# A change to a kernel

A Trainium2 kernel in Tile. Each change is traced through the code before it is run; then its result is given, and at the end why.

## The inputs

The reference program's inputs, by name, type and shape:

~~~text
x: float32 [2, 1024, 256]
ctx_1024: float32 [2, 77, 256]
L0_attn_Wq: float32 [256, 1024]
L0_attn_Wk: float32 [256, 1024]
L0_attn_Wv: float32 [256, 1024]
L0_attn_Wo: float32 [1024, 256]
L0_attn_W_feat: float32 [64, 128]
L0_xattn_Wq: float32 [256, 256]
L0_xattn_Wk: float32 [256, 256]
L0_xattn_Wv: float32 [256, 256]
L0_xattn_lambda_q1: float32 [8]
L0_xattn_lambda_q2: float32 [8]
L0_xattn_lambda_k1: float32 [8]
L0_xattn_lambda_k2: float32 [8]
L0_ffn_gate_w: float32 [16, 256]
L0_ffn_e_bias: float32 [16]
L0_ffn_gate_proj: float32 [16, 128, 256]
L0_ffn_up_proj: float32 [16, 128, 256]
L0_ffn_down_proj: float32 [16, 256, 128]
L0_ffn_shared_gate_w: float32 [128, 256]
L0_ffn_shared_up_w: float32 [128, 256]
L0_ffn_shared_down_w: float32 [256, 128]
~~~

## The kernel

This version passes the check below. Parts that the changes do not touch are left out, as marked.

~~~python
import math
from contextlib import ExitStack
import concourse.bass as bass
import concourse.tile as tile
from concourse import mybir
from concourse.bass import ts
from concourse.masks import make_identity
from concourse._compat import with_exitstack
FP = mybir.dt.float32
FR = mybir.dt.float32r
BF = mybir.dt.bfloat16
HP = mybir.dt.float16
I32 = mybir.dt.int32
U32 = mybir.dt.uint32
AF = mybir.ActivationFunctionType
ALU = mybir.AluOpType
# ... lines 17 to 27 stand in the diff
QP = 2
EPS_DEN = 1e-6
NCTX = 77
XH, XHALF, XDH = 16, 8, 16
LAMBDA_INIT = 0.8
NSTK, SR, SH = 8, 32, 4
VCH = -(-XH // 2 * NCTX // P)
VLAST = XH // 2 * NCTX - (VCH - 1) * P
XU = 2
# ... lines 37 to 48 stand in the diff
def halves(h):
    return slice(h * HD, (h + 1) * HD), slice((1 - h) * HD, (2 - h) * HD)
@with_exitstack
def decoder_layer(
    ctx: ExitStack,
    tc: tile.TileContext,
    x, xT, ctxT,
    a_wq, a_wk, a_wv, a_wo, a_wf,
    x_wqT, x_wkT, x_wvT, lq1, lq2, lk1, lk2,
    gate_wT, e_bias, guT, downT, sgT, suT, sdT,
    tables,
    out,
):
    nc = tc.nc
    PSUM = bass.MemoryType.PSUM
    const = ctx.enter_context(tc.tile_pool(name="const", bufs=1))
    psum = ctx.enter_context(tc.tile_pool(name="psum", bufs=2, space=PSUM))
# ... lines 66 to 79 stand in the diff
    nc.gpsimd.memset(causal, 1.0)
    nc.gpsimd.affine_select(
        out=causal, in_=causal, pattern=[[1, P]], compare_op=ALU.is_ge,
        fill=0.0, base=0, channel_multiplier=-1,
    )
    lnf = const.tile([P, 1], FP, name="lnf")
    nc.gpsimd.memset(lnf, -0.5 * math.log(NF))
    mhalf = const.tile([P, NT], FP, name="mhalf")
    nc.gpsimd.memset(mhalf, -0.5)
    before = const.tile([P, NE, NE], FP, name="before")
    nc.gpsimd.memset(before, 1.0)
    nc.gpsimd.affine_select(
        out=before, in_=before, pattern=[[1, NE], [-1, NE]], compare_op=ALU.is_gt,
        fill=0.0, base=0, channel_multiplier=0,
    )
    tab = const.tile([P, NTAB], FP, name="tab")
    nc.sync.dma_start(out=tab, in_=tables)
    own = tab[:, 0:SH]
    vown = tab[:, SH : SH + VCH * VHD].rearrange("p (c h) -> p c h", h=VHD)
    at = SH + VCH * VHD
# ... lines 100 to 111 left out
    bias = const.tile([P, NE], FP, name="bias")
# ... lines 113 to 127 left out
    def layernorm(xb, n, who):
        mv = stats.tile([P, n, 2], FP, tag=f"mv{who}", name="mv")
        for t in range(n):
            st = stats.tile([P, 6], FP, tag=f"st{who}", name="st")
            nc.vector.bn_stats(st, xb[:, t, :])
            nc.vector.bn_aggr(mv[:, t, :], st)
        ve = stats.tile([P, n], FP, tag=f"ve{who}", name="ve")
        nc.vector.tensor_scalar(ve, mv[:, :, 1], LN_EPS, None, ALU.add)
        rstd = stats.tile([P, n], FP, tag=f"rstd{who}", name="rstd")
        nc.gpsimd.tensor_tensor(rstd, ve, mhalf[:, 0:n], ALU.pow)
        shift = stats.tile([P, n], FP, tag=f"shift{who}", name="shift")
        nc.vector.scalar_tensor_tensor(
            shift, mv[:, :, 0], -1.0, rstd, ALU.mult, ALU.mult
        )
        for t in range(n):
            nc.scalar.activation(
                xb[:, t, :], xb[:, t, :], AF.Identity,
                scale=rstd[:, t : t + 1], bias=shift[:, t : t + 1],
            )
    stats = ctx.enter_context(tc.tile_pool(name="st", bufs=2))
    w2 = ctx.enter_context(tc.tile_pool(name="w2", bufs=1))
    pb = ctx.enter_context(tc.tile_pool(name="pb", bufs=2))
    dram = ctx.enter_context(
        tc.tile_pool(name="dram", bufs=1, space=bass.MemoryType.DRAM)
    )
    p1 = ExitStack()
# ... lines 154 to 159 stand in the diff
    wf = []
    for h in range(2):
        mine, other = halves(h)
        w = w1.tile([P, NF], FP, name=f"wf{h}")
# ... lines 164 to 197 stand in the diff
                mm3(pv[:, cc, :], [
                    ((xTb[0][:, kc, ts(c, P)], xTb[1][:, kc, ts(c, P)]),
                     (wvh[0][:, kc, :], wvh[1][:, kc, :])) for kc in range(KC)
                ])
            nc.scalar.copy(
# ... lines 203 to 260 stand in the diff
                    else:
                        nc.vector.tensor_tensor(Sn, pS, S, ALU.add)
                    state[pr] = Sn
                for h in range(2):
                    nc.tensor.matmul(
                        pn[:, cc, h, :], ats[h][:, c, :], vx[:, c, 2 * hp + h, :],
                        start=True, stop=(S is None),
                    )
                    if S is not None:
                        nc.tensor.matmul(
                            pn[:, cc, h, :], qps[h][:, ts(c, P)], S[:, h, :],
                            start=False, stop=True,
                        )
            den = stats.tile([P, 2, 2], FP, tag="den", name="den")
            nc.vector.tensor_scalar(den, pn[:, :, :, HD], EPS_DEN, None, ALU.add)
            rec = stats.tile([P, 2, 2], FP, tag="rec", name="rec")
            nc.vector.reciprocal(rec, den)
            nc.vector.tensor_tensor(
                y[:, ts(c2, 2), :].rearrange("p c (h d) -> p c h d", h=2),
                pn[:, :, :, 0:HD],
                bc(rec.unsqueeze(3), [P, 2, 2, HD]),
# ... lines 282 to 300 stand in the diff
                mm3(po[:, tt, :], [
                    ((yTh[:, hp, ts(t, P)], yTl[:, hp, ts(t, P)]),
                     (woh[0][:, hp, :], woh[1][:, hp, :]))
                    for hp in range(QP)
                ])
            nc.vector.tensor_tensor(
# ... lines 307 to 313 stand in the diff
        def first_part(i, pr):
            if pr == 0:
                made["x"] = load_xT(i)
                load_x(i)
            wqk = [
                load_w(w, ALL, ts(pr, P), [P, KC, P], f"w{nm}", f"w{nm}{pr}", 2)
# ... lines 320 to 360 stand in the diff
    def load2(src, n, name):
        t = w2.tile([P, KC, n], FP, name=name)
        nc.sync.dma_start(out=t, in_=src.rearrange("(kc p) n -> p kc n", p=P))
        return t
    def cross_weights():
        xwq = w2.tile([P, KC, D], FP, name="xwq")
        nc.sync.dma_start(out=xwq, in_=x_wqT.rearrange("(kc p) n -> p kc n", p=P))
        lprod = w2.tile([P, 2, XHALF], FP, name="lprod")
        nc.vector.tensor_tensor(lprod, lam4[:, 0:2, :], lam4[:, 2:4, :], ALU.mult)
        lsum = w2.tile([P, 2], FP, name="lsum")
        nc.vector.tensor_reduce(lsum, lprod, AX.X, ALU.add)
        lexp = w2.tile([P, 2], FP, name="lexp")
        nc.scalar.activation(lexp, lsum, AF.Exp)
        nlam = w2.tile([P, 1], FP, name="nlam")
        nc.vector.tensor_scalar(
            nlam, lexp[:, 1:2], lexp[:, 0:1], LAMBDA_INIT, ALU.subtract, ALU.subtract
        )
        return xwq, nlam
    def context(b):
        cT = pb.tile([P, KC, NCTX], FP, tag="cT", name="cT", bufs=1)
# ... lines 381 to 386 stand in the diff
            for kc in range(KC):
                nc.tensor.matmul(
# ... lines 389 to 394 stand in the diff
        nc.sync.dma_start(
            out=kdr.rearrange("s g p n -> p (s g) n"),
            in_=kq.rearrange("p s g n -> p (s g) n"),
        )
        kst = pb.tile([P, NSTK, NCTX], FP, tag="e", name="kst")
        for j in range(4):
            nc.sync.dma_start(
                out=kst[ts(j, SR), :, :],
                in_=kdr[j % 2].rearrange("g (m r) n -> r (g m) n", r=SR),
            )
        kd = w2.tile([P, NSTK, SH, NCTX], FR, tag="kd", name=f"kd{b}")
        for s in range(NSTK):
            nc.gpsimd.tensor_tensor(
                kd[:, s], bc(kst[:, s, :].unsqueeze(1), [P, SH, NCTX]),
                bc(own.unsqueeze(2), [P, SH, NCTX]), ALU.mult,
# ... lines 410 to 413 left out
        for kc in range(KC):
# ... lines 415 to 417 left out
        vc = pb.tile([NCTX, D], FP, tag="t2", name="vc")
# ... lines 419 to 433 left out
            out=vf[0:VLAST, :, VCH - 1, :], in_=vdr[:, n:, :].rearrange("g p d -> p g d")
        )
        vbd = w2.tile([P, 2, VCH, VHD, XDH], FP, tag="vbd", name=f"vbd{b}")
        for g in range(2):
            for p, c in ((P, slice(0, VCH - 1)), (VLAST, slice(VCH - 1, VCH))):
                nn = c.stop - c.start
                nc.vector.tensor_tensor(
                    vbd[0:p, g, c],
                    bc(vf[0:p, g, c, :].unsqueeze(2), [p, nn, VHD, XDH]),
# ... lines 443 to 449 stand in the diff
        for kc in range(KC):
            for t in range(XU):
                nc.tensor.transpose(pt[:, kc, t, :], xb[:, t, ts(kc, P)], ident)
        nc.scalar.copy(xT_, pt.rearrange("p k t n -> p k (t n)"))
        return xT_
    def mm(out, terms):
# ... lines 456 to 468 stand in the diff
        nc.sync.dma_start(
            out=qdr.rearrange("s g p n -> p (s g) n"),
            in_=qx.rearrange("p s g n -> p (s g) n"),
        )
        qst = pb.tile([P, NSTK, n], FR, tag="qst", name="qst", bufs=2)
        for j in range(4):
            nc.gpsimd.dma_start(
                out=qst[ts(j, SR), :, :],
# ... lines 477 to 498 stand in the diff
        r2 = r.rearrange("p (h s) -> p h s", s=2)
        c = stats.tile([P, XH // 2], FP, tag="xc", name="xc")
        nc.vector.scalar_tensor_tensor(
            c, r2[:, :, 1], nlam, den.rearrange("p (h s) -> p h s", s=2)[:, :, 0],
            ALU.mult, ALU.mult,
        )
        e2 = e.rearrange("p (h s) n -> p h s n", s=2)
        d = pb.tile([P, XH // 2, NCTX], FP, tag="d", name="d")
        n = XH // 4
        for h in range(n):
            nc.vector.scalar_tensor_tensor(
                d[:, h, :], e2[:, h, 1, :], c[:, h : h + 1], e2[:, h, 0, :],
                ALU.mult, ALU.add,
            )
        nc.gpsimd.tensor_tensor(
            d[:, n:], e2[:, n:, 1, :], bc(c[:, n:].unsqueeze(2), [P, XH // 2 - n, NCTX]),
            ALU.mult,
        )
        nc.gpsimd.tensor_tensor(d[:, n:], d[:, n:], e2[:, n:, 0, :], ALU.add)
        return d.rearrange("p h n -> p (h n)"), r2[:, :, 0]
    def cross_out(i, t, g, d, r, vbd):
        parts = []
        for c0, c1 in ((0, 4), (4, VCH)):
            pd = ps([P, 4, P], "pd")
            dT = pb.tile([P, 4, P], FP, tag="t2", name="dT")
            rows = P if c1 < VCH else VLAST
# ... lines 525 to 530 left out
        po = ps([P, XH // 2 * XDH], "pxo")
        for c, rows, dTc in parts:
# ... lines 533 to 544 left out
        xb = xs[i][:, t, ts(g, XH // 2 * XDH)]
        nc.vector.tensor_tensor(xb, o.rearrange("p h d -> p (h d)"), xb, ALU.add)
    def moe_weights(pool):
# ... lines 548 to 550 left out
        for kc in range(KC):
            nc.sync.dma_start(out=sh[:, kc, 0:INTER], in_=sgT[ts(kc, P), :])
            nc.sync.dma_start(out=sh[:, kc, INTER:D], in_=suT[ts(kc, P), :])
        nc.sync.dma_start(out=sh[:, KC, :], in_=sdT)
        return gw, sh
    def rank(val, n, tag):
        other = bc(val.unsqueeze(2), [P, XU, n, n])
        mine = bc(val.unsqueeze(3), [P, XU, n, n])
        eq = pb.tile([P, XU, n, n], FP, tag="t2", name="eq")
        gt = pb.tile([P, XU, n, n], FP, tag="t2", name="gt")
        nc.vector.tensor_tensor(eq, other, mine, ALU.is_equal)
        nc.vector.tensor_tensor(
            eq, eq, bc(before[:, 0:n, 0:n].unsqueeze(1), [P, XU, n, n]), ALU.mult
        )
        nc.vector.tensor_tensor(gt, other, mine, ALU.is_gt)
        nc.vector.tensor_tensor(gt, gt, eq, ALU.add)
        rk = stats.tile([P, XU, n], FP, tag=tag, name=tag)
        nc.vector.tensor_reduce(rk, gt, AX.X, ALU.add)
# ... lines 569 to 575 stand in the diff
            nc.sync.dma_start(
                out=batch["x2"][ts(at // XU, XU * P), :].rearrange("(t p) d -> p t d", p=P),
                in_=xb,
            )
            x2 = transposed(xb, "x2")
            pl = ps([P, XU, NE], "pl")
            for t in range(XU):
                mm(pl[:, t, :], [(x2[:, kc, ts(t, P)], gw[:, kc, :]) for kc in range(KC)])
            made["x2"], made["pl"] = x2, pl
        def ranks():
            pl = made["pl"]
            sc = stats.tile([P, XU, NE], FP, tag="sc", name="sc")
            nc.scalar.activation(sc, pl, AF.Exp, scale=-1.0)
            nc.vector.tensor_scalar(sc, sc, 1.0, None, ALU.add)
            nc.vector.reciprocal(sc, sc)
            v = stats.tile([P, XU, NE], FP, tag="v", name="v")
            nc.vector.tensor_tensor(v, sc, bc(bias.unsqueeze(1), [P, XU, NE]), ALU.add)
            NTG = XU * NG
            vp = v.rearrange("p t (g a b) -> p (t g) a b", g=NG, b=2)
            mm = stats.tile([P, NTG, 2, 2], FP, tag="mm", name="mm")
# ... lines 596 to 631 left out
        def shared_expert():
            x2 = made["x2"]
            n = XU * P
            pg = ps([P, 2, n], "pgs")
            for g in range(2):
                mm(pg[:, g, :], [(shared[:, kc, ts(g, P)], x2[:, kc, :])
                                 for kc in range(KC)])
            hid = gated(pg[:, 0, :], pg[:, 1, :], pb, "s", [P, n])
            po = ps([P, XU, D], "pso")
            for t in range(XU):
                mm(po[:, t, :], [(hid[:, ts(t, P)], shared[:, KC, :])])
            nc.vector.scalar_tensor_tensor(xb, po, 0.5, xb, ALU.mult, ALU.add)
        return [logits, shared_expert, ranks]
    def gated(g, u, pool, tag, shape, bufs=1):
        th = pool.tile(shape, FP, tag=f"{tag}th", name=f"{tag}th", bufs=bufs)
        nc.scalar.activation(th, g, AF.Tanh, scale=0.5)
        nc.vector.scalar_tensor_tensor(th, th, 1.0, g, ALU.add, ALU.mult)
# ... lines 649 to 658 stand in the diff
            "rank": pb.tile([P, n, NE], FP, tag=f"brank{b}", name="brank", bufs=1),
            "sel": pb.tile([P, n, NE], BF, tag=f"bsel{b}", name="bsel", bufs=1),
        }
    def dispatch(batch):
        sel, erk = batch["sel"], batch["rank"]
        n, slots = batch["n"], batch["slots"]
        pc = ps([P, n + 1, NE], "pc")
        nc.tensor.matmul(
            pc[:, 0:n, :], tri, sel, start=True, stop=False, skip_group_check=True
# ... lines 668 to 678 left out
        cmp = pb.tile([P, NE, n], FP, tag="t2", name="dcmp")
# ... lines 680 to 683 left out
        nt = stats.tile([P, NE], FP, tag="nt", name="nt")
        nc.vector.tensor_reduce(nt, cmp, AX.X, ALU.add)
        bf = pb.tile([P, NE, NE], FP, tag="t2", name="dbf")
        nc.vector.tensor_tensor(
            bf, before, bc(nt.unsqueeze(1), [P, NE, NE]), ALU.mult
        )
        t0 = stats.tile([P, NE], FP, tag="t0", name="t0")
        nc.vector.tensor_reduce(t0, bf, AX.X, ALU.add)
        t1 = stats.tile([P, NE], FP, tag="t1", name="t1")
        nc.vector.tensor_tensor(t1, t0, nt, ALU.add)
        ec = pb.tile([1, slots, NE], FP, tag="e", name="dec")
        nc.vector.tensor_tensor(
            ec, bc(t1[0:1].unsqueeze(1), [1, slots, NE]),
            bc(col[0:1, 0:slots].unsqueeze(2), [1, slots, NE]), ALU.is_le,
        )
        ef = stats.tile([1, slots], FP, tag="ef", name="ef")
# ... lines 700 to 706 stand in the diff
        nc.vector.tensor_scalar(t0, t0, float(P), None, ALU.mult)
        nc.vector.tensor_tensor(
            pos, pc[:, 0:n, :], bc(t0.unsqueeze(1), [P, n, NE]), ALU.add
        )
        oh = pb.tile([P, n, NE], FP, tag="doh", name="doh", bufs=1)
        pw = pb.tile([P, n, NE], FP, tag="dpw", name="dpw", bufs=1)
        slot = pb.tile([P, TOP_K, n], FP, tag="dslot", name="dslot", bufs=1)
        wk = pb.tile([P, TOP_K, n], FP, tag="dwk", name="dwk")
        for k in range(TOP_K):
            nc.vector.tensor_scalar(oh, erk, float(k), None, ALU.is_equal)
            for src, dst in ((pos, slot), (batch["w"], wk)):
                nc.vector.tensor_tensor(pw, oh, src, ALU.mult)
                nc.vector.tensor_reduce(dst[:, k, :], pw, AX.X, ALU.add)
        batch["wk"] = wk
        si = pb.tile([P, TOP_K, n], I32, tag="dsi", name="dsi")
# ... lines 722 to 731 left out
        pt = ps([P, slots], "ptok")
        for k in range(TOP_K):
            for t0_ in range(0, n, NT):
# ... lines 735 to 741 left out
                nc.vector.tensor_tensor(
                    om, bc(col[:, 0:slots].unsqueeze(1), [P, NT, slots]),
                    bc(sf[:, k, tt].unsqueeze(2), [P, NT, slots]), ALU.is_equal,
                )
                nc.gpsimd.tensor_tensor(
                    om, om, bc(tok[:, tt].unsqueeze(2), [P, NT, slots]), ALU.mult
                )
                for t in range(NT):
                    nc.tensor.matmul(
                        pt, oj[:, t, :], om[:, t, :],
                        start=(k + t0_ + t == 0),
                        stop=(k == TOP_K - 1 and t0_ + t == n - 1),
                    )
        ti = pb.tile([P, slots], I32, tag="dti", name="dti")
        nc.vector.tensor_copy(ti, pt)
# ... lines 757 to 765 stand in the diff
                nc.gpsimd.indirect_dma_start(
                    out=yk, out_offset=None, in_=batch["y"],
                    in_offset=bass.IndirectOffsetOnAxis(
                        ap=batch["slot"].bitcast(U32)[:, k, t : t + 1], axis=0
                    ),
                )
                nc.vector.scalar_tensor_tensor(
                    xb[:, 0, :], yk, batch["wk"][:, k, t : t + 1], xb[:, 0, :],
# ... lines 774 to 792 stand in the diff
            lag = 1
            for n in range(20):
                for j, u in enumerate(unit):
                    if n >= j * lag and next(u, None) is not None:
                        yield
        def stages(u):
            weigh(u, 0)
            yield True
            for n in range(1, 1 + 2 * XU):
                weigh(u, n)
                if len(waiting[u]) > 1:
                    waiting[u].pop(0)()
                yield True
            waiting[u].pop(0)()
            yield True
# ... lines 808 to 817 stand in the diff
                nc.gpsimd.indirect_dma_start(
                    out=xg[:, j, :], out_offset=None, in_=batch["x2"],
                    in_offset=bass.IndirectOffsetOnAxis(
                        ap=batch["token"].bitcast(U32)[:, 2 * s + j : 2 * s + j + 1],
                        axis=0,
                    ),
                )
            xgs[s] = xg
        def turn(s):
            xg = xgs.pop(s)
            px = ps([P, 2, KC, P], "pxg")
            for j in range(2):
                for kc in range(KC):
# ... lines 831 to 870 stand in the diff
                out=batch["y"][ts(s, 2 * P), :].rearrange("(j p) d -> p j d", p=P), in_=y
# ... lines 872 to 885 stand in the diff
            dispatch(groups[b])
            moe.append(experts(groups[b]))
            moe.append(combine(groups[b]))
            yield
    def step(work, due):
        while due >= 1 and work:
            if next(work[0], work) is work:
                work.pop(0)
            else:
                due -= 1
        return due if work else 0.0
    made, moe, side = {}, [], []
    main = attention()
    due = 0.0
    for i in range(NBLK):
        if i == 1:
            xwq, nlam = cross_weights()
            gw, shared = moe_weights(w2)
            groups = [new_group(b) for b in range(len(GROUPS))]
# ... lines 905 to 924 stand in the diff
_LAM = [f"L0_xattn_lambda_{s}" for s in ("q1", "q2", "k1", "k2")]
def kernel(**inputs):
    import numpy as np
    import concourse.bacc as bacc
    from concourse.bass_utils import run_bass_kernel_spmd
    a = {k: np.asarray(v) for k, v in inputs.items()}
    x = a["x"].reshape(B * T, D)
    args = {"x": x, "xT": x.T, "ctxT": a["ctx_1024"].transpose(0, 2, 1)}
    for n in _ATTN:
        args[n] = a[n]
    for n in ("Wq", "Wk", "Wv"):
        args[f"L0_xattn_{n}T"] = a[f"L0_xattn_{n}"].T
    for n in _LAM:
        args[n] = a[n].reshape(1, XHALF)
    args["gate_wT"] = a["L0_ffn_gate_w"].T
# ... lines 940 to 958 left out
    for name, v in args.items():
        v = np.ascontiguousarray(v)
        arrays[f"in_{name}"] = v
        aps.append(
            nc.dram_tensor(
# ... lines 964 to 966 left out
    aps.append(nc.dram_tensor("out_0", (B * T, D), FP, kind="ExternalOutput").ap())
# ... lines 968 to 971 left out
~~~

## The check

Each version is built for the chip and then run in the instruction-level simulator with its race detector on. The run must end, and the outputs must be finite and agree with the reference within bounds. A version can fail by a data race, a semaphore race, a deadlock, NaN or inf, wrong values, a read of memory that it has not written, or a refusal by the build. The simulator fills memory that was never written with NaN and refuses most reads of bytes that still belong to an earlier tile. Tile gives a tile its slot at its first write; tiles of one tag take their slots in the order in which the code first writes them, while other ready work may be reordered; a deadlock over slots is found when the kernel is built.

## Change 1, to the kernel above

~~~diff
--- before.py
+++ after.py
@@ -17,11 +17,10 @@
 AX = mybir.AxisListType
 P = 128
 B, T, D = 2, 1024, 256
-ROW = T // P
-SIZES = (4, 4, 4, 2, 2)
-STARTS = [sum(SIZES[:i]) for i in range(len(SIZES))]
-NBLK = len(SIZES)
-NT = max(SIZES)
+BLK = 512
+NBLK = B * T // BLK
+BPB = T // BLK
+NT = BLK // P
 KC = D // P
 H, HD, NF = 16, 64, 128
 NPAIR = H // 2
@@ -37,12 +36,13 @@
 VHD = 3
 NE, INTER = 16, 128
 TOP_K = 4
-GROUPS = ((0, 3), (3, 5))
-TMAX = max(sum(SIZES[a:b]) for a, b in GROUPS)
+GROUPS = ((0, 3), (3, 4))
+TMAX = max((b - a) * NT for a, b in GROUPS)
 NG, EPG = 4, 4
 TOPK_GROUP, SCALING = 2, 2.5
 LN_EPS = 1e-5
 NTAB = SH + VCH * VHD + P + 2 * TMAX
+PER_PAIR, PER_CROSS = 2.5, 2
 FMAX = 3.4028234663852886e38
 def bc(ap, shape):
     return ap.to_broadcast(shape)
@@ -66,14 +66,14 @@
     BANKS = {"pj": 2, "nm": 2, "x": 4}
     PS = {
         "pj": "pv ppq ppk pfqp pfkpT pat pk pxg py",
-        "nm": "pn pS pyT po pgu",
+        "nm": "pn pS pyT po pgu pht",
         "x": "s pkx pvx pt pq pd pxo pl pgs pso pc ptok",
     }
     PS = {n: tag for tag, names in PS.items() for n in names.split()}
     def ps(shape, name):
         tag = PS[name]
         return psum.tile(shape, FP, tag=tag, name=name, bufs=BANKS[tag])
-    xs = [const.tile([P, n, D], FP, name=f"xs{i}") for i, n in enumerate(SIZES)]
+    xs = [const.tile([P, NT, D], FP, name=f"xs{i}") for i in range(NBLK)]
     ident = const.tile([P, P], FP, name="ident")
     make_identity(nc, ident)
     causal = const.tile([P, P], FP, name="causal")
@@ -154,6 +154,8 @@
     w1 = p1.enter_context(tc.tile_pool(name="w1", bufs=1))
     pa = p1.enter_context(tc.tile_pool(name="pa", bufs=2))
     ph = p1.enter_context(tc.tile_pool(name="ph", bufs=3))
+    p2 = ExitStack()
+    pw = p2.enter_context(tc.tile_pool(name="pw", bufs=2))
     wf_raw = w1.tile([P, NF], FP, name="wf_raw")
     nc.sync.dma_start(out=wf_raw[0:HD, :], in_=a_wf)
     nc.sync.dma_start(out=wf_raw[HD:P, :], in_=a_wf)
@@ -164,34 +166,32 @@
         nc.vector.tensor_copy(w[mine, :], wf_raw[mine, :])
         nc.gpsimd.memset(w[other, :], -0.5)
         wf.append(w)
-    def tokens(i):
-        return slice(STARTS[i] * P, (STARTS[i] + SIZES[i]) * P)
     def load_xT(i):
-        n = SIZES[i] * P
-        h = pa.tile([P, KC, n], FR, tag="xTh", name=f"xTh{i}", bufs=1)
-        l = pa.tile([P, KC, n], FR, tag="xTl", name=f"xTl{i}", bufs=1)
+        h = pw.tile([P, KC, BLK], FR, tag="xTh", name=f"xTh{i}", bufs=1)
+        l = pw.tile([P, KC, BLK], FR, tag="xTl", name=f"xTl{i}", bufs=1)
         for kc in range(KC):
-            raw = pa.tile([P, n], FP, tag="raw", name=f"xraw{i}", bufs=2)
-            nc.sync.dma_start(out=raw, in_=xT[ts(kc, P), tokens(i)])
+            raw = pw.tile([P, BLK], FP, tag="raw", name=f"xraw{i}", bufs=2)
+            nc.sync.dma_start(out=raw, in_=xT[ts(kc, P), ts(i, BLK)])
             split(h[:, kc, :], l[:, kc, :], raw)
         return h, l
     def load_x(i):
         nc.sync.dma_start(
-            out=xs[i], in_=x[tokens(i), :].rearrange("(t p) d -> p t d", p=P)
+            out=xs[i], in_=x[ts(i, BLK), :].rearrange("(t p) d -> p t d", p=P)
         )
     def load_w(src, rows, cols, shape, tag, name, bufs):
-        raw = pa.tile(shape, FP, tag="raw", name=f"{name}r", bufs=2)
+        raw = pw.tile(shape, FP, tag="raw", name=f"{name}r", bufs=2)
         nc.sync.dma_start(
             out=raw, in_=src[rows, cols].rearrange("(c p) n -> p c n", p=P)
         )
-        h = pa.tile(shape, FR, tag=f"{tag}h", name=f"{name}h", bufs=bufs)
-        l = pa.tile(shape, FR, tag=f"{tag}l", name=f"{name}l", bufs=bufs)
+        pool = pa if tag == "wo" else pw
+        h = pool.tile(shape, FR, tag=f"{tag}h", name=f"{name}h", bufs=bufs)
+        l = pool.tile(shape, FR, tag=f"{tag}l", name=f"{name}l", bufs=bufs)
         split(h, l, raw)
         return h, l
-    def values(xTb, wvh, nt):
-        vx = pa.tile([P, nt, 2 * QP, HD + 1], FP, tag="vx", name="vx")
+    def values(xTb, wvh):
+        vx = pa.tile([P, NT, 2 * QP, HD + 1], FP, tag="vx", name="vx")
         nc.gpsimd.memset(vx[:, :, :, HD : HD + 1], 1.0)
-        for c2 in range(nt // 2):
+        for c2 in range(NT // 2):
             pv = ps([P, 2, 2 * QP * HD], "pv")
             for cc in range(2):
                 c = 2 * c2 + cc
@@ -203,58 +203,58 @@
                 vx[:, ts(c2, 2), :, 0:HD], pv.rearrange("p c (h d) -> p c h d", d=HD)
             )
         return vx
-    def stacks(xTb, w, nm, n):
-        pp = ps([P, n], f"pp{nm}")
+    def stacks(xTb, w, nm):
+        pp = ps([P, BLK], f"pp{nm}")
         mm3(pp, [((w[0][:, kc, :], w[1][:, kc, :]),
                   (xTb[0][:, kc, :], xTb[1][:, kc, :])) for kc in range(KC)])
         out = []
         for h in range(2):
             mine, other = halves(h)
-            s = pa.tile([P, n], FP, tag="st", name=f"{nm}s{h}", bufs=6)
+            s = pa.tile([P, BLK], FP, tag="st", name=f"{nm}s{h}", bufs=6)
             nc.scalar.copy(s[mine, :], pp[mine, :])
             nc.scalar.activation(s[other, :], pp[mine, :], AF.Square)
             out.append(s)
         return out
-    def feature(s, h, nm, n):
-        pf = ps([P, n], f"pf{nm}")
+    def feature(s, h, nm):
+        pf = ps([P, BLK], f"pf{nm}")
         nc.tensor.matmul(pf, wf[h], s, start=True, stop=True)
-        f = ph.tile([P, n], FP, tag=nm, name=nm, bufs=4 if nm == "qp" else 2)
+        f = ph.tile([P, BLK], FP, tag=nm, name=nm, bufs=4 if nm == "qp" else 2)
         nc.scalar.activation(f, pf, AF.Exp, bias=lnf)
         return f
-    def inside(qp, kpT, last, nt):
-        pat = ps([P, nt, P], "pat")
-        for c in range(nt):
+    def inside(qp, kpT, last):
+        pat = ps([P, NT, P], "pat")
+        for c in range(NT):
             nc.tensor.matmul(
                 pat[:, c, :], kpT[:, ts(c, P)], qp[:, ts(c, P)], start=True, stop=True
             )
-        at = ph.tile([P, nt, P], FP, tag="at", name="at", bufs=2)
+        at = ph.tile([P, NT, P], FP, tag="at", name="at", bufs=2)
         nc.vector.scalar_tensor_tensor(
-            at, pat, FMAX, bc(causal.unsqueeze(1), [P, nt, P]), ALU.min, ALU.mult
-        )
-        n = nt - 1 if last else nt
-        pk = ps([P, nt, NF], "pk")
+            at, pat, FMAX, bc(causal.unsqueeze(1), [P, NT, P]), ALU.min, ALU.mult
+        )
+        n = NT - 1 if last else NT
+        pk = ps([P, NT, NF], "pk")
         for c in range(n):
             nc.tensor.transpose(pk[:, c, :], kpT[:, ts(c, P)], ident)
-        kp = ph.tile([P, nt, NF], FP, tag="kp", name="kp", bufs=2)
+        kp = ph.tile([P, NT, NF], FP, tag="kp", name="kp", bufs=2)
         nc.scalar.copy(kp[:, 0:n, :], pk[:, 0:n, :])
         return at, kp
     state = [None] * NPAIR
-    def outputs(pr, first, last, qps, ats, kps, vx, nt):
+    def outputs(pr, first, last, qps, ats, kps, vx, yTh, yTl):
         hp = pr % QP
-        y = pa.tile([P, nt, 2 * HD], FP, tag="y", name="y", bufs=1)
-        for c2 in range(nt // 2):
+        y = pa.tile([P, NT, 2 * HD], FP, tag="y", name="y", bufs=1)
+        for c2 in range(NT // 2):
             pn = ps([P, 2, 2, HD + 1], "pn")
             for cc in range(2):
                 c = 2 * c2 + cc
                 S = None if first and c == 0 else state[pr]
-                if not (last and c == nt - 1):
+                if not (last and c == NT - 1):
                     pS = ps([P, 2, HD + 1], "pS")
                     for h in range(2):
                         nc.tensor.matmul(
                             pS[:, h, :], kps[h][:, c, :], vx[:, c, 2 * hp + h, :],
                             start=True, stop=True,
                         )
-                    kept = {"tag": f"S{pr}", "bufs": 1} if c == nt - 1 else {"tag": "S"}
+                    kept = {"tag": f"S{pr}", "bufs": 1} if c == NT - 1 else {"tag": "S"}
                     Sn = pa.tile([P, 2, HD + 1], FP, name=f"S{pr}", **kept)
                     if S is None:
                         nc.vector.tensor_copy(Sn, pS)
@@ -282,19 +282,18 @@
                 ALU.mult,
             )
         return y
-    def turned(pr, y, yTh, yTl, nt):
+    def turned(pr, y, yTh, yTl):
         hp = pr % QP
-        pyT = ps([P, nt, P], "pyT")
-        for c in range(nt):
+        pyT = ps([P, NT, P], "pyT")
+        for c in range(NT):
             nc.tensor.transpose(pyT[:, c, :], y[:, c, :], ident)
         pyT = pyT.rearrange("p c t -> p (c t)")
         nc.scalar.copy(yTh[:, hp, :], pyT)
         nc.vector.tensor_tensor(
             yTl[:, hp, :], pyT, yTh[:, hp, :].bitcast(FP), ALU.subtract
         )
-    def projected(i, qt, yTh, yTl):
-        woh = load_w(a_wo, ts(qt, QP * P), ALL, [P, QP, D], "wo", f"wo{qt}", 1)
-        for t2 in range(SIZES[i] // 2):
+    def projected(i, qt, woh, yTh, yTl):
+        for t2 in range(NT // 2):
             po = ps([P, 2, D], "po")
             for tt in range(2):
                 t = 2 * t2 + tt
@@ -307,7 +306,7 @@
                 xs[i][:, ts(t2, 2), :], po, xs[i][:, ts(t2, 2), :], ALU.add
             )
         if qt == NPAIR // QP - 1:
-            layernorm(xs[i], SIZES[i], "a")
+            layernorm(xs[i], NT, "a")
     ALL = slice(0, D)
     def attention():
         made = {}
@@ -320,41 +319,46 @@
                 for w, nm in ((a_wq, "q"), (a_wk, "k"))
             ]
             made["stacks"] = [
-                stacks(made["x"], w, nm, SIZES[i] * P) for w, nm in zip(wqk, ("q", "k"))
+                stacks(made["x"], w, nm) for w, nm in zip(wqk, ("q", "k"))
             ]
             if pr % QP == 0:
                 qt = pr // QP
                 wvh = load_w(
                     a_wv, ALL, ts(qt, QP * P), [P, KC, QP * P], "wv", f"wv{qt}", 1
                 )
-                made["vx"] = values(made["x"], wvh, SIZES[i])
+                made["vx"] = values(made["x"], wvh)
+            else:
+                qt = pr // QP
+                made["wo"] = load_w(
+                    a_wo, ts(qt, QP * P), ALL, [P, QP, D], "wo", f"wo{qt}", 1
+                )
         order = [(i, pr) for i in range(NBLK) for pr in range(NPAIR)]
         first_part(*order[0])
         behind = None
         for n, (i, pr) in enumerate(order):
-            nt = SIZES[i]
-            first = STARTS[i] % ROW == 0
-            last = (STARTS[i] + nt) % ROW == 0
+            first = i % BPB == 0
+            last = i % BPB == BPB - 1
             (qst, kst), vx = made["stacks"], made["vx"]
             feats = [
-                (feature(qst[h], h, "qp", nt * P), feature(kst[h], h, "kpT", nt * P))
-                for h in range(2)
+                (feature(qst[h], h, "qp"), feature(kst[h], h, "kpT")) for h in range(2)
             ]
             if behind is not None:
                 turned(*behind[1])
                 if behind[0] is not None:
                     projected(*behind[0])
-            ats, kps = zip(*[inside(*feats[h], last, nt) for h in range(2)])
+            ats, kps = zip(*[inside(*feats[h], last) for h in range(2)])
             if n + 1 < len(order):
                 first_part(*order[n + 1])
+                if n + 2 == len(order):
+                    yield "loaded"
             if pr % QP == 0:
-                yTh = pa.tile([P, QP, nt * P], FR, tag="yTh", name="yTh", bufs=1)
-                yTl = pa.tile([P, QP, nt * P], FR, tag="yTl", name="yTl", bufs=1)
+                yTh = pa.tile([P, QP, BLK], FR, tag="yTh", name="yTh", bufs=1)
+                yTl = pa.tile([P, QP, BLK], FR, tag="yTl", name="yTl", bufs=1)
             y = outputs(
-                pr, first, last, [f[0] for f in feats], ats, kps, vx, nt
-            )
-            done = (i, pr // QP, yTh, yTl) if pr % QP == QP - 1 else None
-            behind = (done, (pr, y, yTh, yTl, nt))
+                pr, first, last, [f[0] for f in feats], ats, kps, vx, yTh, yTl
+            )
+            done = (i, pr // QP, made["wo"], yTh, yTl) if pr % QP == QP - 1 else None
+            behind = (done, (pr, y, yTh, yTl))
             yield i
         turned(*behind[1])
         projected(*behind[0])
@@ -381,6 +385,7 @@
         nc.sync.dma_start(out=cT, in_=ctxT[b].rearrange("(kc p) n -> p kc n", p=P))
         xwk = pb.tile([P, KC, D], FP, tag="e", name="xwk")
         nc.sync.dma_start(out=xwk, in_=x_wkT.rearrange("(kc p) n -> p kc n", p=P))
+        kx = w2.tile([P, 2, SH, NCTX], FP, tag="kx", name=f"kx{b}")
         kq = pb.tile([P, 2, 2, NCTX], FP, tag="t2", name="kq")
         for g in range(2):
             pk = ps([P, NCTX], "pkx")
@@ -389,6 +394,10 @@
                     pk, xwk[:, kc, ts(g, P)], cT[:, kc, :],
                     start=(kc == 0), stop=(kc == KC - 1),
                 )
+            nc.vector.tensor_tensor(
+                kx[:, g], bc(pk.unsqueeze(1), [P, SH, NCTX]),
+                bc(own.unsqueeze(2), [P, SH, NCTX]), ALU.mult,
+            )
             nc.vector.tensor_copy(kq[:, 0, g, :].bitcast(FR), pk)
             nc.vector.tensor_tensor(kq[:, 1, g, :], pk, kq[:, 0, g, :], ALU.subtract)
         kdr = dram.tile([2, 2, P, NCTX], FP, name=f"kdr{b}")
@@ -443,7 +452,7 @@
                     bc(vown[0:p, c, :].unsqueeze(3), [p, nn, VHD, XDH]),
                     ALU.mult,
                 )
-        return kd, vbd
+        return (kd, kx), vbd
     def transposed(xb, nm):
         xT_ = pb.tile([P, KC, XU * P], FP, tag="xa", name=nm)
         pt = ps([P, KC, XU, P], "pt")
@@ -456,13 +465,17 @@
         for n, (l, r) in enumerate(terms):
             nc.tensor.matmul(out, l, r, start=(n == 0), stop=(n == len(terms) - 1))
     SCALE = 1.0 / math.sqrt(XHALF)
-    def cross_queries(i, u, xwq):
+    def cross_queries(i, u, xwq, direct):
         x1 = transposed(xs[i][:, ts(u, XU), :], "x1")
         n = XU * P
-        qx = pb.tile([P, 2, 2, n], FP, tag="e", name="qx")
         pq = ps([P, 2, n], "pq")
         for g in range(2):
             mm(pq[:, g, :], [(xwq[:, kc, ts(g, P)], x1[:, kc, :]) for kc in range(KC)])
+        if direct:
+            q = pb.tile([P, 2, n], FP, tag="qst", name="q", bufs=2)
+            nc.scalar.copy(q, pq)
+            return q
+        qx = pb.tile([P, 2, 2, n], FP, tag="e", name="qx")
         nc.scalar.copy(qx[:, 0].bitcast(FR), pq)
         nc.vector.tensor_tensor(qx[:, 1], pq, qx[:, 0], ALU.subtract)
         qdr = dram.tile([2, 2, P, n], FP, name=f"qdr{i}{u}")
@@ -477,22 +490,27 @@
                 in_=qdr[j // 2].rearrange("g (m r) n -> r (g m) n", r=SR),
             )
         return qst
-    def cross_weigh(qst, g, kd, nlam):
+    def cross_weigh(qst, g, kd, nlam, direct):
+        def scores(g, m):
+            s = ps([P, SH, NCTX], "s")
+            if direct:
+                rows = ts(m, SR)
+                q, k = qst[rows, g, :], kd[1][rows, g]
+            else:
+                q, k = qst[:, g * NSTK // 2 + m, :], kd[0][:, g * NSTK // 2 + m]
+            nc.tensor.matmul(s, q, k, start=True, stop=True)
+            return s
         e = pb.tile([P, XH, NCTX], FP, tag="e", name="e")
+        den = stats.tile([P, XH], FP, tag="xden", name="xden")
         mx = stats.tile([P, XH], FP, tag="mx", name="mx")
         for m in range(NSTK // 2):
-            s = ps([P, SH, NCTX], "s")
-            nc.tensor.matmul(
-                s, qst[:, g * NSTK // 2 + m, :], kd[:, g * NSTK // 2 + m],
-                start=True, stop=True,
-            )
+            s = scores(g, m)
             hs = ts(m, SH)
             nc.vector.tensor_reduce(mx[:, hs], s, AX.X, ALU.max)
             nc.vector.tensor_tensor(
                 e[:, hs, :], s, bc(mx[:, hs].unsqueeze(2), [P, SH, NCTX]), ALU.subtract
             )
         nc.scalar.activation(e, e, AF.Exp, scale=SCALE)
-        den = stats.tile([P, XH], FP, tag="xden", name="xden")
         nc.vector.tensor_reduce(den, e, AX.X, ALU.add)
         r = stats.tile([P, XH], FP, tag="xr", name="xr", bufs=3)
         nc.vector.reciprocal(r, den)
@@ -569,7 +587,7 @@
         return rk
     def route(i, u, gw, shared, batch):
         xb = xs[i][:, ts(u, XU), :]
-        at = STARTS[i] - batch["tile"] + u * XU
+        at = (i - batch["block"]) * NT + u * XU
         made = {}
         def logits():
             layernorm(xb, XU, "x")
@@ -649,10 +667,10 @@
         nc.vector.tensor_tensor(th, th, u, ALU.mult)
         return th
     def new_group(b):
-        n = sum(SIZES[slice(*GROUPS[b])])
+        n = (GROUPS[b][1] - GROUPS[b][0]) * NT
         slots = n * TOP_K + NE
         return {
-            "tile": STARTS[GROUPS[b][0]], "n": n, "slots": slots,
+            "block": GROUPS[b][0], "n": n, "slots": slots,
             "x2": dram.tile([n * P, D], FP, name=f"x2d{b}"),
             "y": dram.tile([slots * P, D], FP, name=f"yd{b}"),
             "w": pb.tile([P, n, NE], FP, tag=f"bw{b}", name="bw", bufs=1),
@@ -700,7 +718,7 @@
         nc.vector.tensor_reduce(ef, ec, AX.X, ALU.add)
         ei = pb.tile([1, slots], I32, tag="ei", name="ei")
         nc.vector.tensor_scalar(
-            ei, ef, float(NE - 1), None, ALU.min
+            ei, ef, float(NE - 1), float(D), ALU.min, ALU.mult
         )
         batch["expert"] = ei
         pos = pb.tile([P, n, NE], FP, tag="dpos", name="dpos", bufs=1)
@@ -757,9 +775,7 @@
         batch["token"] = ti
     def combine(batch):
         for t in range(batch["n"]):
-            at = batch["tile"] + t
-            i = max(j for j in range(NBLK) if STARTS[j] <= at)
-            ti = at - STARTS[i]
+            i, ti = batch["block"] + t // NT, t % NT
             xb = xs[i][:, ti : ti + 1, :]
             for k in range(TOP_K):
                 yk = pe.tile([P, D], FP, tag="yk", name="yk", bufs=8)
@@ -774,19 +790,21 @@
                     ALU.mult, ALU.add,
                 )
             layernorm(xb, 1, "c")
-            nc.sync.dma_start(out=out[ts(at, P), :], in_=xb[:, 0, :])
+            nc.sync.dma_start(out=out[ts(i * NT + ti, P), :], in_=xb[:, 0, :])
             yield
     def cross(i, ctxb, batch):
         kd, vbd = ctxb
+        tail = i == NBLK - 1
         def weigh(u, n):
             if n == 0:
-                qsts[u] = cross_queries(i, u, xwq)
+                qsts[u] = cross_queries(i, u, xwq, tail)
                 return
             t, g = u * XU + (n - 1) // 2, (n - 1) % 2
-            d, r = cross_weigh(qsts[u][:, :, ts(t % XU, P)], g, kd, nlam)
+            q = qsts[u][:, :, ts(t % XU, P)]
+            d, r = cross_weigh(q, g, kd, nlam, tail)
             waiting[u].append(lambda: cross_out(i, t, g, d, r, vbd))
         def units():
-            unit = [stages(u) for u in range(SIZES[i] // XU)]
+            unit = [stages(u) for u in range(NT // XU)]
             for u in unit:
                 next(u)
                 yield
@@ -808,10 +826,26 @@
             for part in route(i, u, gw, shared, batch):
                 part()
                 yield True
-        qsts, waiting = {}, [[] for _ in range(SIZES[i] // XU)]
+        qsts, waiting = {}, ([], [])
         yield from units()
+    def expert_weights():
+        gu = w3.tile([P, KC, NE, D], FP, name="wgu")
+        dn = w3.tile([P, NE, D], FP, name="wdn")
+        EH = 4
+        for e0 in range(0, NE, EH):
+            es = slice(e0, e0 + EH)
+            for kc in range(KC):
+                nc.sync.dma_start(
+                    out=gu[:, kc, es, :],
+                    in_=guT[es, ts(kc, P), :].rearrange("e p n -> p e n"),
+                )
+            nc.sync.dma_start(
+                out=dn[:, es, :], in_=downT[es, :, :].rearrange("e p n -> p e n")
+            )
+        return gu.rearrange("p c e d -> p c (e d)"), dn.rearrange("p e d -> p (e d)")
     def experts(batch):
-        xgs, xts, hids, gus, dns, regs = {}, {}, {}, {}, {}, {}
+        gu, dn = made["experts"]
+        xgs, xts, hids, regs = {}, {}, {}, {}
         def gather(s):
             xg = pe.tile([P, 2, D], FP, tag="xg", name="xg", bufs=4)
             for j in range(2):
@@ -831,40 +865,33 @@
                     nc.tensor.transpose(px[:, j, kc, :], xg[:, j, ts(kc, P)], ident)
             xts[s] = pe.tile([P, 2, KC, P], FP, tag="xgT", name="xgT", bufs=3)
             nc.scalar.copy(xts[s], px)
-        def load(s):
+        def up(s):
             if s % EL == 0:
                 _, regs[s // EL] = nc.values_load_multi_w_load_instructions(
                     batch["expert"][0:1, 2 * s : 2 * (s + EL)],
-                    engines=[mybir.EngineType.SP], min_val=0, max_val=NE - 1,
+                    engines=[mybir.EngineType.PE], min_val=0, max_val=(NE - 1) * D,
                     skip_runtime_bounds_check_because="clamped where it is computed",
                 )
-            gus[s], dns[s] = [], []
+            xT_ = xts.pop(s)
+            pg = ps([P, 2, 2, INTER], "pgu")
             for j in range(2):
                 r = regs[s // EL][2 * (s % EL) + j]
-                gu = pe.tile([P, KC, D], FP, tag="gu", name="gu", bufs=12)
-                nc.sync.dma_start(
-                    out=gu,
-                    in_=guT[bass.ds(r, 1), :, :].rearrange("e (k p) n -> p (e k) n", p=P),
-                )
-                dn = pe.tile([P, D], FP, tag="dn", name="dn", bufs=12)
-                nc.sync.dma_start(
-                    out=dn, in_=downT[bass.ds(r, 1), :, :].rearrange("e p n -> p (e n)")
-                )
-                gus[s].append(gu)
-                dns[s].append(dn)
-        def up(s):
-            xT_, gu = xts.pop(s), gus.pop(s)
-            pg = ps([P, 2, 2, P], "pgu")
+                mm(pg[:, j].rearrange("p h i -> p (h i)"), [
+                    (xT_[:, j, kc, :], gu[:, kc, bass.ds(r, D)]) for kc in range(KC)
+                ])
+            hids[s] = gated(pg[:, :, 0], pg[:, :, 1], pe, "e", [P, 2, INTER], 2)
+        def over(s):
+            pt = ps([P, 2, P], "pht")
             for j in range(2):
-                for h in range(2):
-                    mm(pg[:, h, j, :], [(gu[j][:, kc, ts(h, INTER)], xT_[:, j, kc, :])
-                                        for kc in range(KC)])
-            hids[s] = gated(pg[:, 0], pg[:, 1], pe, "e", [P, 2, P], 2)
+                nc.tensor.transpose(pt[:, j, :], hids[s][:, j, :], ident)
+            hids[s] = pe.tile([P, 2, P], FP, tag="hT", name="hT", bufs=2)
+            nc.scalar.copy(hids[s], pt)
         def down(s):
-            hid, dn = hids.pop(s), dns.pop(s)
+            hid = hids.pop(s)
             py = ps([P, 2, D], "py")
             for j in range(2):
-                mm(py[:, j, :], [(hid[:, j, :], dn[j])])
+                r = regs[s // EL][2 * (s % EL) + j]
+                mm(py[:, j, :], [(hid[:, j, :], dn[:, bass.ds(r, D)])])
             y = pe.tile([P, 2, D], FP, tag="ey", name="ey", bufs=3)
             nc.scalar.copy(y, py)
             nc.sync.dma_start(
@@ -872,14 +899,14 @@
             )
         EL = 4
         n = batch["slots"] // 2
-        for s in range(n + 4):
-            for stage, ahead in ((load, 0), (gather, 0), (turn, 2), (up, 3), (down, 4)):
+        for s in range(n + 5):
+            for stage, ahead in ((gather, 0), (turn, 2), (up, 3), (over, 4), (down, 5)):
                 if 0 <= s - ahead < n:
                     stage(s - ahead)
             yield
     def behind(i):
-        if STARTS[i] % ROW == 0:
-            made["ctx"] = context(STARTS[i] // ROW)
+        if i % BPB == 0:
+            made["ctx"] = context(i // BPB)
         b = [i < g[1] for g in GROUPS].index(True)
         yield from cross(i, made["ctx"], groups[b])
         if i == GROUPS[b][1] - 1:
@@ -905,20 +932,26 @@
         if i > 0:
             side.append(behind(i - 1))
         for _ in range(NPAIR):
-            next(main)
-            due = step(side, due + 2.5)
+            if next(main) == "loaded":
+                p2.close()
+                w3 = ctx.enter_context(
+                    tc.tile_pool(name="w3", bufs=1, side="right", reuse_waits="tile")
+                )
+                made["experts"] = expert_weights()
+                next(main)
+            due = step(side, due + PER_PAIR)
     next(main, None)
     p1.close()
+    pe = ctx.enter_context(tc.tile_pool(name="pe", bufs=2, reuse_waits="tile"))
     step(side, 100)
-    pe = ctx.enter_context(tc.tile_pool(name="pe", bufs=2))
     side.append(behind(NBLK - 1))
     due = 0.0
     while side:
         step(side, 1)
-        due = step(moe, due + 3)
+        due = step(moe, due + PER_CROSS)
     last, rest = moe[-2:], moe[:-2]
     due = 0.0
-    while last:
+    while last or rest:
         step(last, 1)
         due = step(rest, due + 1)
 _ATTN = ["L0_attn_Wq", "L0_attn_Wk", "L0_attn_Wv", "L0_attn_Wo", "L0_attn_W_feat"]
~~~

### Trace

1. The hunks in order.
   - Constants: `SIZES`/`STARTS` go; `BLK = 512`, `NBLK = 4`, `BPB = 2`, `NT = 4`. `GROUPS = ((0,3),(3,4))`, `TMAX = 12`; `PER_PAIR`, `PER_CROSS`.
   - `PS`: new name `pht` under tag `nm` (2 banks). `xs` uniform.
   - New pool `pw` under `p2`, for `xTh`, `xTl`, `raw` and weights other than `wo`.
   - `values`, `stacks`, `feature`, `inside`, `outputs`, `turned`: uniform shapes.
   - `projected` takes `woh`, loaded in `first_part` for odd `pr`. A `yield "loaded"` is added.
   - `context`: new `kx`, written by DVE from PSUM; returns `(kd, kx)`.
   - `cross_queries`, `cross_weigh`: a `direct` path for the last block.
   - `dispatch`: `ei` is scaled by `D`.
   - `cross`: `tail`. `expert_weights`: resident weights in pool `w3`, right side, `reuse_waits="tile"`.
   - `experts`: registers on PE, matmul operands indexed by register, new `over`.
   - Driver: `p2.close()`, `w3`, `pe` opened earlier, loop to `while last or rest`.

2. Block constants. B·T = 2048, so NBLK = 4, two blocks per batch row. Old sizes 4,4,4,2,2 gave groups of 12 and 4 tiles; new groups are 12 and 4. `TMAX` stays 12 and `NTAB` is unchanged, so `tables` keeps its width. `first = i % 2 == 0` resets the state at blocks 0 and 2, matching T = 1024. Closed.

3. Does the weight `wo` survive to its use? For pair n, the order is feature, `turned`/`projected` of behind, `inside`, `first_part(n+1)`, outputs, then `done` takes `made["wo"]`. At n with pr = 1, `first_part(n)` (run at n-1) loaded `wo0` as pr = 1 is odd. But `first_part(n+1)`, pr = 2, runs before `done`; 2 is even and writes `vx`, not `wo`. So `made["wo"]` is still `wo0`. At n with pr = 2 `projected` reads it, before `first_part(pr = 3)` writes the next `wo` with `bufs=1`. The read precedes the next write in program order. `vx` is captured at the top of the loop before `first_part` replaces it, with two slots. Closed.

4. The "loaded" yield. Order length is 32. The yield occurs inside n = 30, after `first_part(order[31])`, so all `load_w` calls are done. The driver calls `next(main)` eight times per block; for i = 3, trips pr 0 to 5 yield n = 24..29; the trip for n = 30 gets "loaded", does `p2.close()`, then `next(main)` yields i = 3; the last trip yields n = 31. Then `next(main, None)` finishes. Are `pw` tiles used after closing? `made["stacks"]` are in `pa`, `vx` in `pa`, `woh` in `pa`. `made["x"]` is not read again. The inner `made` of `attention` is local. Closed.

5. Stack order of pools: `p2`'s pool opens last after `w1`, `pa`, `ph`, so `p2.close()` releases the top of the left stack. `w2`, `pb` and `dram` opened before. `w3` lies on the right side, permitted to cover the freed `pw` bytes. `p1.close()` then frees `ph`, `pa`, `w1`, and `pe` opens on the left. `reuse_waits="tile"` asks for waits per earlier tile. The keyword's handling is the builder's; no printed line shows it lacking.

6. Space of `w3`: `wgu` is 2·16·256·4 = 32768 bytes; `wdn` 16·256·4 = 16384; together 48 KiB per partition. `pw`: `xTh`, `xTl` 4 KiB each; `raw` 2 slots at max of 512·4 and 256 floats·... : [P,2,128] is 1 KiB, [P,QP,D] 2 KiB, so 4 KiB; `wqh/l`, `wkh/l` with two slots at 1 KiB, 8 KiB; `wv` 2 KiB each of two, or 2·128·4 = 1 KiB each, 2 KiB. About 22 KiB is freed, so w3 needs around 26 KiB beyond it. `kx` adds 2·4·77·4 = 2464 bytes. Does it fit? The live pools: `xs` 16 KiB; `tab` etc. small; `w2`: `xwq` 2 KiB, `kd` 8·4·77·4 = 9856, `vbd` 2·5·3·16·4 = 1920, `gw`/`sh` about 3 KiB. `pb`: `e` two slots of 16·77·4 = 4928 (or qx 4096), `t2` the rank's 2·16·16·4 = 2 KiB twice, `qst` 2·8 KiB, `d` 2·2464, batch tiles. `pa`: `st` 6·2 KiB, `vx` 2·4·4·65·4 = 8320, `y` 2 KiB, `yTh/l` 8 KiB, `wo` 4 KiB, S about 7 KiB. `ph`: `qp` 8, `kpT` 4, `at` 4, `kp` 4 KiB. Sum: pa 42, ph 20, w1 1.5, pb about 60, w2 20, const 25, w3 48: about 215 at the coarse upper end, against 208. Several `pb` tags are in omitted lines, so the total cannot be formed exactly; it is a risk.

7. Is `om` in `dispatch` large? [P, NT, slots] with slots = 12·4+16 = 64 is 512 bytes in `HP`; unchanged from the old 12-tile group. `pw` as a local name in `dispatch` shadows the pool only inside that function. Closed.

8. The direct path. `kx[:, g]` is [128, 4, 77], rows masked by `own`. Stacked scheme: stack m of half g holds partitions 32m..32m+31 replicated from the hi and lo parts. In direct, `rows = ts(m, 32)`, `q = qst[rows, g, tokens]`, K = 32, `k = kx[rows, g]`, [32,4,77], N = 308 within a bank. Does `own` index by p mod 32? With r = 0..31 in each of four blocks and head h at r // 8, stacked `kst[ts(j,SR)]` holds r in every quadrant, so `own` has period 32 and the direct mask is right. Both operands are FP32 and start at partition 32m for m = 0..3; row groups 0/32/64/96 are allowed by the Trainium skill on the tensor engine.

9. Row tiles and PSUM. The four direct matmuls use different row tiles. The Trainium skill's PSUM page says writes from different row tiles into one bank at the same time collide. Each `s` is its own `psum.tile` of tag `x` with 4 banks, 1232 bytes, one bank each. m = 0..3 use four slots if consecutive; other `x` tiles rotate, and a slot returns only after its DVE readers `tensor_reduce` and the subtract, which wait for the matmul. So two row tiles never write one bank at once. Closed.

10. `tail` uses `q` under tag `qst`, FP [P,2,256] against FR [P,8,256]; slots sized to the maximum. `q[:, :, ts(t % XU, P)]` indexes tokens in the last dimension in both. `cross_weigh` passes FP with FP; `kd` FR with FR. `waiting = ([], [])` serves NT // XU = 2 units. `kx` has `tag="kx"`, one slot; `kx1` is written in `context(1)` at i = 2, and no direct read uses `kx0`. Closed.

11. `ei`: min 15, times 256, max 3840 = `max_val`. `gu[:, kc, bass.ds(r, 256)]` covers 16·256 = 4096 columns. `pg` is [P,2,2,128], 2 KiB, one bank; `mm` over j: group j = 0 finishes its two kc before j = 1 starts, so a clearing start does not harm. Output partitions are slots' tokens, columns gate then up; `pg[:, :, 0]` is gate, [P,2,128]. `over` transposes to [inter, token]; `down` uses it as stationary with `dn` rows = inter. Values agree. The row layout: `guT[es, ts(kc,P), :]` matches the old `(k p)`.

12. Pipeline of `regs`: `up` at s loads every 4 values of s, `down` two steps later reads `regs[s//4]`; each key is kept, so up to two sets of 8 PE registers are live, though no Python reference is dropped. Slot pairs: n = 32 and 16, divisible by 4. The old SP count per load was the same, with fewer live steps. PE registers are allocated by liveness, per the bacc layer. `hT` is produced in the stage order turn, up, over, down; `ehth` with 2 slots: `up(s)` writes before `over(s-1)` reads; two slots hold both. `hT`: `over(s)` writes before `down(s-1)`; two slots. `pgu`/`pht` on `nm` and `pxg`/`py` on `pj` are consumed within their stage.

13. `made["experts"]` is set on the outer `made`; `experts(batch)` is a generator, run by `step(moe)` after the main loop, or created in `behind(2)` earlier but not started. `pe` is opened before `step(side, 100)`, which may run `dispatch` only. `combine` and `experts` use `pe` later. Driver end: `last = moe[-2:]`, with `while last or rest`; `step` on an empty list returns 0. `rest` holds group 0's work; `due + 1` each trip. Closed. `step(last, 1)` and `rest` do not share PSUM tiles across yields: `experts` holds none across stages.

14. Weighing. Tracing closes the values, the row tiles and the pool lifetimes. The riskiest access is `wgu` over the freed `pw` bytes, closed by `p2.close()` after the last `load_w` and the requested `reuse_waits`. The remaining doubt is whether 48 KiB of `w3` fits beside `pa` and `ph`. The constants look sized for it, but the total lies in omitted lines. A pass is the forecast, with a build refusal for space next.

Verdict before the run: it passes the check (chance of passing: 66 in 100).

### Result

The version passed the check.

## Why change 1 passed

A near version deadlocked:

~~~text
DeadlockException: Deadlock detected!
Tile e_8031 (needed by I-8037, InstTensorTensor from kernel.py::522) is waiting for a slot of tag 'e' (without tag= or offset=, a tile's tag is its name) of pool 'pb' (bufs=2); all of that tag's slots are held by qx_7942, qx_7970.
Tile s_8128 (needed by I-8129, InstMatmult from kernel.py::499) is waiting for a slot of tag 'x' of pool 'psum' (bufs=4); all of that tag's slots are held by s_8034, s_8038, s_8042, s_8046.
If the tiles on a line above must be live at the same time, raise bufs= for their tag or give some of them another tag.
  line 1012, in kernel: with tile.TileContext(nc, schedule_with_timeline_sim=True) as tc:
~~~

From that version to this one (the hunks that bear on the fault; 6 others are left out):

~~~diff
--- before.py
+++ after.py
@@ -468,11 +469,12 @@
         x1 = transposed(xs[i][:, ts(u, XU), :], "x1")
         n = XU * P
-        qx = pb.tile([P, 2, 2, n], FP, tag="e", name="qx")
         pq = ps([P, 2, n], "pq")
         for g in range(2):
             mm(pq[:, g, :], [(xwq[:, kc, ts(g, P)], x1[:, kc, :]) for kc in range(KC)])
         if direct:
-            nc.scalar.copy(qx[:, 0], pq)
-            return qx[:, 0]
+            q = pb.tile([P, 2, n], FP, tag="qst", name="q", bufs=2)
+            nc.scalar.copy(q, pq)
+            return q
+        qx = pb.tile([P, 2, 2, n], FP, tag="e", name="qx")
         nc.scalar.copy(qx[:, 0].bitcast(FR), pq)
         nc.vector.tensor_tensor(qx[:, 1], pq, qx[:, 0], ALU.subtract)
~~~

The easiest place to break is the life of the direct queries. `units()` first runs `next(u)` on both units, so `weigh(u, 0)` makes both query tiles before any `cross_weigh`. Each tile is then read by that unit's four later `weigh` calls. Two tiles are therefore live throughout, whatever their tag.

In the near version they were `qx`, under `tag="e"` of `pb` with two slots, and `return qx[:, 0]` kept them alive. `cross_weigh` needs a third slot of that tag for its own `e`. The message shows this: `e_8031`, needed by the InstTensorTensor I-8037, waits while `qx_7942` and `qx_7970` hold both slots. I-8037 is likely the subtract into `e`. The `qx` slots come free only after matmuls of later `cross_weigh` calls. The `s` line is likely a consequence: score tiles whose subtract cannot run keep the four slots of `x`, so `s_8128` waits too.

Here the direct branch allocates `q = pb.tile([P, 2, n], FP, tag="qst", name="q", bufs=2)` and returns before `qx` exists. Two units hold exactly two `qst` slots, and `e` stays free for scores. On the other path `qx` is read only by the split and the DMA to `qdr`, so it is released. The deciding rule comes from the message: tiles live at once must not exceed the slots of their tag.

On a chip. No chip run of this version is shown, and a pass in the simulator leaves that open.

The trace in hindsight. The forecast was right. Step 10 came nearest: it put `q` under `qst` and counted two units, but checked only size, indexing and dtypes. It never counted live tiles against `bufs=2`, nor asked what `e` still needed, so the main risk stayed open.

False: step 6, "1 KiB each, 2 KiB": `wv` is [P, 2, 256], 2 KiB each, 4 KiB for h and l, so `pw` frees 24 KiB, not "About 22 KiB", and `w3` needs 24 KiB beyond it, not "around 26 KiB". Step 6, "S about 7 KiB": eight kept tiles plus two slots, 520 bytes each padded to 544, make 5440 bytes. Step 12, "`ehth`": the tag is `eth`. Step 13, "which may run `dispatch` only": `behind(2)` yields 19 times (18 in `cross`, one after `dispatch`) and the eight trips of `i = 3` grant 20 turns, so `step(side, 100)` finds nothing left to run.

The pass settles the space doubt, which rested on left-out lines, and the `reuse_waits` guess in the build.

To carry over. When a path returns a tile that used to be scratch, count how many copies live at once across the interleaved units, and check that this tag's slots also cover every other tile needed before they are released.
